# Graph attention layer followed by a hyperbolic graph layer

A Trainium2 kernel in raw Bass, and a series of changes to it. Each change is traced through the code, then its result is given.

Each engine has its own program, and semaphores order them; ScalarE and VectorE queues are strict FIFO, as the Trainium skill's page "PSUM — Partial Sum Buffer" states. After normalisation and projections, a flag read from `fast` picks a fast or a general branch of the attention. In the fast branch pair `s` of `HT` is the tiles `s` and `s + HT`, and its work is spread over neighbouring steps: PE forms scores, DVE adds the adjacency and takes row maxima, ACT exponentiates and puts row sums in `esum`, PE turns and weighs the values, and DVE's `tile_out` scales by `tot`, adds `x` and centres. Buffers indexed by `par` alternate between two slots, while `adjU` has one slot whose two column halves the sync engine reloads separately. A second layer then multiplies the centred rows by a weight, maps them to points and averages them over the adjacency.

## The inputs

The reference program's inputs, by name, type and shape:

~~~text
x: float32 [4096, 256]
adj: float32 [4096, 4096]
L0_gnn_ptr: int32 [33]
L0_gnn_Wq: float32 [256, 256]
L0_gnn_bq: float32 [256]
L0_gnn_Wk: float32 [256, 256]
L0_gnn_bk: float32 [256]
L0_gnn_Wv: float32 [256, 256]
L0_gnn_bv: float32 [256]
L1_gnn_W: float32 [256, 256]
~~~

## The kernel

This version passes the check below. Parts that the changes do not touch are left out, as marked.

~~~python
import concourse.bass as bass
from concourse import mybir
from contextlib import ExitStack
F32 = mybir.dt.float32
BF16 = mybir.dt.bfloat16
F32R = mybir.dt.float32r
I32 = mybir.dt.int32
ALU = mybir.AluOpType
ACT = mybir.ActivationFunctionType
AX = mybir.AxisListType
P = 128
LN_EPS = 1e-5
FAR = -1.0e6
FLOOR = 1e-20
EPS = 1e-10
CLIP = 1.0 - 1e-7
TINY_ARG = 0.25
PUSHED_OUT = 1.0e30
UPPER_BANK = (5, 0)
POINT_FUNCTIONS = [(ACT.Sqrt, 0), (ACT.Sqrt, 1), (ACT.Sqrt, 2), (ACT.Ln, 5), (ACT.Tanh, 3)]
FINISH_FUNCTIONS = [(ACT.Sqrt, 0), (ACT.Sqrt, 1), (ACT.Ln, 5), (ACT.Tanh, 2), (ACT.Sqrt, 1), (ACT.Ln, 5),
                    (ACT.Sqrt, 1), (ACT.Tanh, 1)]
def graph_layers_kernel(nc, x, adj, ptr, Wq, bq, Wk, bk, Wv, bv, W, out):
    N, D = x.shape
    T = N // P
    HT = T // 2
    KD = D // P
    CH = 512
    BPC = CH // P
    NG = N // CH
    HALF = N // 2
    HC = HALF // CH
    NPTR = ptr.shape[0]
    XW = D + 2
    HALF_SCALE = 0.5 / float(D) ** 0.5
# ... lines 36 to 41 left out
    with ctx:
        def sb(name, shape, dt=F32):
            return ctx.enter_context(nc.sbuf_tensor(name, shape, dt))
        def sem(name):
            return ctx.enter_context(nc.semaphore(name))
        x1_dram = nc.dram_tensor("x1_scratch", [N, D], F32, kind="Internal").ap()
# ... lines 48 to 98 left out
        def place(name, shape, where, offset=0, dt=F32):
            return nc.alloc_sbuf_tensor_at(name, shape, dt, offset=region[where] + offset)
# ... lines 101 to 108 left out
        def place_small(name, shape, dt=F32):
            words = 1
            for n in shape[1:]:
                words *= n
            first = next(small)
            for _ in range(words // P - 1):
                next(small)
            return place(name, shape, "small", first, dt)
# ... lines 117 to 158 left out
        bank = [ctx.enter_context(nc.psum_tensor(f"bank{i}", [P, CH], F32)) for i in range(8)]
# ... lines 160 to 181 left out
        s_key_lo = sem("upper_keys_low_ready")
        s_v_ps = sem("values_in_psum")
        s_v = sem("values_copied")
        s_window = sem("adj_upper_window_in")
        s_beside = sem("adj_upper_rest_in")
        s_adjL = [sem("adj_lower_in0"), sem("adj_lower_in1")]
        s_xt = [sem("x_pair_in0"), sem("x_pair_in1")]
        s_x1_out = sem("x1_stored")
        s_q = sem("queries_staged")
        s_qk = sem("scores_in_psum")
        s_qk_used = sem("scores_read")
        s_seen = sem("waits_carried_for_reduces")
        s_sync_seen = sem("waits_carried_for_addresses")
        s_maxU = sem("upper_maximum_ready")
        s_maxL = sem("lower_maximum_ready")
        s_expU = sem("upper_exp_done")
        s_own = sem("own_exp_done")
        s_own_m = sem("own_exp_masked")
        s_expL = sem("lower_exp_done")
        s_pT_ps = sem("exp_turned")
        s_pT = sem("turned_exp_copied")
        s_pv = sem("group_of_values_summed")
        s_x1 = sem("x1_ready")
        s_cent = sem("centred_ready")
        s_csq = sem("centred_squared")
        s_cT_ps = sem("centred_turned")
        s_cT = sem("centred_copied")
        s_mx_ps = sem("product_in_psum")
        s_mx = sem("product_copied")
        g_adj = sem("general_adj_in")
        g_qk = sem("general_scores_in_psum")
# ... lines 213 to 233 left out
        def wait(eng, s, value):
            if not isinstance(value, int) or value > 0:
                eng.wait_ge(s, value)
        def always(eng):
            eng.wait_ge(s_ident, 3)
        def pipeline(eng, n, step, peel=1):
            for s in range(peel):
                step(s, s % 2)
            with eng.Fori(0, (n - 2 * peel) // 2) as i:
                step(2 * i + peel, peel % 2)
                step(2 * i + peel + 1, 1 - peel % 2)
            for s in range(n - peel, n):
                step(s, s % 2)
        def is_step(s, value):
            return isinstance(s, int) and s == value
        def after(s, value):
            return not isinstance(s, int) or s > value
        def turns(s, par):
            return 16 * ((s - par) // 2 + 1) if isinstance(s, int) else s * 8 - 8 * par + 16
        block = ctx.enter_context(nc.Block())
        @block.sync
        def _(sp):
# ... lines 256 to 266 left out
            def x_group(g, par):
                sp.wait_ge(s_hT_ps, g - 1)
                sp.dma_start(xin[:, par], x_g[g]).then_inc(s_xin[par], 16)
# ... lines 270 to 272 left out
            def x_pair(s, par, view):
                wait(sp, s_x1, 2 * s - 2)
                sp.dma_start(xt[:, par], view[s]).then_inc(s_xt[par], 16)
            def x1_store(s, view):
                sp.wait_ge(s_x1, 2 * s + 2)
                sp.dma_start(view[s], x1[:, :, :]).then_inc(s_x1_out, 16)
            def mean_adj(t):
                sp.dma_start(adjL[:, t % 2], adj_t[t]).then_inc(d_adj[t % 2], 16)
            sp.wait_ge(s_fast, 1)
            flag = sp.value_load(fast[0:1, 0:1], min_val=0, max_val=1)
            with sp.If(flag > 0):
                sp.dma_start(adjU[:, HALF:N], adj_t[HT][:, HALF:N]).then_inc(s_window, 16)
                sp.dma_start(adjU[:, 0:HALF], adj_t[HT][:, 0:HALF]).then_inc(s_beside, 16)
                sp.dma_start(adjL[:, 0], adj_t[0]).then_inc(s_adjL[0], 16)
                sp.wait_ge(s_v_ps, 2 * NG)
                def step(s, par):
                    if not is_step(s, HT - 1):
                        sp.wait_ge(s_qk_used, (HC + 1) * s + HC)
                        sp.dma_start(adjU[:, HALF:N], adj_t[s + HT + 1][:, HALF:N]).then_inc(s_window, 16)
                        wait(sp, s_expL, s)
                        sp.dma_start(adjL[:, 1 - par], adj_t[s + 1]).then_inc(s_adjL[1 - par], 16)
                    if after(s, 1):
                        x1_store(s - 2, x1_halves)
                    x_pair(s, par, x_halves)
                    if not is_step(s, HT - 1):
                        sp.wait_ge(s_expU, s + 1)
                        sp.sem_inc(s_sync_seen, 1)
                        sp.dma_start(adjU[:, 0:HALF], adj_t[s + HT + 1][:, 0:HALF]).then_inc(s_beside, 16)
                pipeline(sp, HT, step, 2)
                x1_store(HT - 2, x1_halves)
                sp.wait_ge(s_expL, HT)
                mean_adj(0)
                mean_adj(1)
                x1_store(HT - 1, x1_halves)
            with sp.Else():
                sp.wait_ge(s_v_ps, 2 * NG)
                def pair(s, par):
                    x_pair(s, par, x_pairs)
                    for slot in range(2):
                        n = 2 * s + slot
                        wait(sp, s_pT_ps, n * NG)
                        sp.dma_start(adjL[:, 0], adj_t[n]).then_inc(g_adj, 16)
                    x1_store(s, x1_pairs)
# ... lines 316 to 321 left out
            def mean_adj_next(t, par):
                sp.wait_ge(d_t_ps, NG * t + NG)
                sp.dma_start(adjL[:, par], adj_t[t + 2]).then_inc(d_adj[par], 16)
# ... lines 325 to 337 left out
        def _(pool):
# ... lines 339 to 347 left out
            def stage(t):
                always(pool)
                pool.tensor_copy(q_hi[:, :, :].rearrange("p k c -> p (k c)"), qx[:, t, 0:D])
                pool.drain()
                pool.tensor_tensor(q_lo[:, :, :].rearrange("p k c -> p (k c)"), qx[:, t, 0:D],
                                   q_hi[:, :, :].rearrange("p k c -> p (k c)").bitcast(F32), ALU.subtract)\
                    .then_inc(s_q, 1)
            def stage_low(t):
                always(pool)
                pool.tensor_copy(q_low[:, :, :].rearrange("p k c -> p (k c)"), qx[:, t, 0:D]).then_inc(s_q, 1)
            with pool.If(flag > 0):
                def stage_pair(s):
                    wait(pool, s_qk, (HC + 1) * s)
                    stage(s + HT)
                    stage_low(s)
                def step(s, par):
                    if not is_step(s, HT - 1):
                        stage_pair(s + 1)
                    pool.wait_ge(s_own, s + 1)
                    always(pool)
                    pool.tensor_tensor(own[:, par, :], own[:, par, :], same[:, par, :], ALU.mult).then_inc(s_own_m, 1)
# ... lines 369 to 371 left out
                def pair(s, par):
                    for slot in range(2):
                        n = 2 * s + slot
                        wait(pool, g_qk, NG * n)
                        stage(n)
                        stage_low(n)
                pipeline(pool, HT, pair)
        @block.tensor
        def _(pe):
# ... lines 381 to 393 left out
            def turn_h(g, par):
                pe.wait_ge(s_norm, g + 1)
                wait(pe, s_hT, KD * g)
                for k in range(KD):
                    for j in range(BPC):
                        last = pe.transpose(bank[k][:, j * P:(j + 1) * P], xin[:, par, j, k * P:(k + 1) * P],
                                            ident[:, :])
                last.then_inc(s_hT_ps, 1)
            def three(dst, a, b, a_cols, b_cols, k_first=True, k_last=True):
                for n, (i, j) in enumerate(((0, 0), (0, 1), (1, 0))):
                    last = pe.matmul(dst, a[i][a_cols], b[j][b_cols], start=(k_first and n == 0),
                                     stop=(k_last and n == 2))
                return last
            hT_parts, wT_parts = (hT_hi, hT_lo), (wT_hi, wT_lo)
            every = slice(None)
            def project(g, par):
                pe.wait_ge(s_hT, KD * (g + 1))
                for w in range(2):
                    for h in range(KD):
                        i = w * KD + h
                        wait(pe, s_kq, 4 * g + i - 3)
                        if w == 1 and g > NG // 2:
                            pe.wait_ge(s_key_lo, KD * (g - NG // 2 - 1) + h + 1)
                        for k in range(KD):
# ... lines 418 to 440 left out
            def turn_cent(s):
                pe.wait_ge(s_cent, 2 * s + 2)
                wait(pe, s_mx, s)
                for slot in range(2):
                    for k in range(KD):
                        last = pe.transpose(bank[7][:, (slot * KD + k) * P:(slot * KD + k + 1) * P],
                                            cent[:, slot, k * P:(k + 1) * P], ident[:, :])
                last.then_inc(s_cT_ps, 1)
            def product(s):
                pe.wait_ge(s_cT, s + 1)
                for slot in range(2):
                    for k in range(KD):
                        last = pe.matmul(bank[7][:, slot * D:(slot + 1) * D], centT[:, slot, k, :], w1[:, k, :],
                                         start=(k == 0), stop=(k == KD - 1))
                last.then_inc(s_mx_ps, 1)
            flag = pe.value_load(fast[0:1, 0:1], min_val=0, max_val=1)
            with pe.If(flag > 0):
                def scores_of(s, par):
                    pe.wait_ge(s_q, 2 * s + 2)
                    for c in range(HC + 1):
                        b = 1 + (par * (HC + 1) + c) % 2
                        wait(pe, s_qk_used, (HC + 1) * s + c - 1)
                        for k in range(KD):
                            if c < HC:
                                last = three(bank[b][:, :], q_parts, keysU_parts, (every, k, every),
                                             (every, k, slice(c * CH, (c + 1) * CH)), k == 0, k == KD - 1)
                            else:
                                last = pe.matmul(bank[b][:, 0:P], q_low[:, k, :], keysL_t[:, k, s, :],
                                                 start=(k == 0), stop=(k == KD - 1))
                        last.then_inc(s_qk, 1)
                def turn(s, par, c):
                    b = (par * (HC + 1) + c) % 2
                    if c == 0:
                        pe.wait_ge(s_expU, s + 1)
                    if c == HC:
                        pe.wait_ge(s_own_m, s + 1)
                    wait(pe, s_pT, (HC + 1) * s + c - 1)
                    if c < HC:
                        for j in range(BPC):
                            last = pe.transpose(bank[3 + b][:, j * P:(j + 1) * P],
                                                scores[:, par, (c * BPC + j) * P:(c * BPC + j + 1) * P], ident[:, :])
                    else:
                        last = pe.transpose(bank[3 + b][:, 0:P], own[:, par, :], ident[:, :])
                    last.then_inc(s_pT_ps, 1)
                def weigh(s, par, c):
                    b = (par * (HC + 1) + c) % 2
                    pe.wait_ge(s_pT, (HC + 1) * s + c + 1)
                    if c < HC:
                        if c == 0:
                            wait(pe, s_x1, 2 * s - 2)
                        for j in range(BPC):
                            last = pe.matmul(bank[UPPER_BANK[par]][:, 0:D], probT[:, b, j, :],
                                             values[:, HT + c * BPC + j, :],
                                             start=(c == 0 and j == 0), stop=(c == HC - 1 and j == BPC - 1))
                    else:
                        wait(pe, s_x1, 2 * s)
                        last = pe.matmul(bank[6][:, 0:D], probT[:, b, 0, :], values[:, s, :], start=True, stop=True)
                    last.then_inc(s_pv, 1)
                def step(s, par):
                    if not is_step(s, HT - 1):
                        scores_of(s + 1, 1 - par)
                    turn(s, par, 0)
                    turn(s, par, 1)
                    if after(s, 1):
                        product(s - 2)
                    for c in range(HC + 1):
                        weigh(s, par, c)
                        if c + 2 <= HC:
                            turn(s, par, c + 2)
                    if after(s, 0):
                        turn_cent(s - 1)
                scores_of(0, 0)
                pipeline(pe, HT, step, 2)
                product(HT - 2)
                turn_cent(HT - 1)
                product(HT - 1)
            with pe.Else():
                def pair(s, par):
                    for slot in range(2):
                        n = 2 * s + slot
                        pe.wait_ge(s_q, 2 * n + 2)
                        for c in range(NG):
                            wait(pe, g_qk_used, NG * n + c - 1)
                            for k in range(KD):
                                if c < NG // 2:
                                    last = pe.matmul(bank[1 + c % 2][:, :], q_low[:, k, :],
                                                     keysL[:, k, c * CH:(c + 1) * CH], start=(k == 0),
                                                     stop=(k == KD - 1))
                                else:
                                    cu = c - NG // 2
                                    last = three(bank[1 + c % 2][:, :], q_parts, keysU_parts, (every, k, every),
                                                 (every, k, slice(cu * CH, (cu + 1) * CH)), k == 0, k == KD - 1)
                            last.then_inc(g_qk, 1)
                        pe.wait_ge(g_mask, n + 1)
                        for c in range(NG):
                            wait(pe, s_pT, NG * n + c - 1)
                            for j in range(BPC):
                                last = pe.transpose(bank[3 + c % 2][:, j * P:(j + 1) * P],
                                                    adjL[:, 0, (c * BPC + j) * P:(c * BPC + j + 1) * P], ident[:, :])
                            last.then_inc(s_pT_ps, 1)
                            pe.wait_ge(s_pT, NG * n + c + 1)
                            if c == 0:
                                wait(pe, s_x1, n - 1)
                            for j in range(BPC):
                                last = pe.matmul(bank[5 + slot][:, 0:D], probT[:, c % 2, j, :],
                                                 values[:, c * BPC + j, :],
                                                 start=(c == 0 and j == 0), stop=(c == NG - 1 and j == BPC - 1))
                            last.then_inc(s_pv, 1)
                    turn_cent(s)
                    product(s)
                pipeline(pe, HT, pair)
            pe.wait_ge(s_mx, HT)
            def turn_adj(t, par, g):
                if g == 0:
                    pe.wait_ge(d_adj[par], turns(t, par))
                wait(pe, d_lo, NG * t + g - 3)
                for j in range(BPC):
                    last = pe.transpose(bank[g % 4][:, j * P:(j + 1) * P],
                                        adjL[:, par, (g * BPC + j) * P:(g * BPC + j + 1) * P], ident[:, :])
                last.then_inc(d_t_ps, 1)
            def mean_part(t, par, g):
                if g == 0:
                    wait(pe, d_nom, t - 1)
                if is_step(t, 0):
                    pe.wait_ge(s_lo, BPC * (g + 1))
                pe.wait_ge(d_lo, NG * t + g + 1)
                for j in range(BPC):
                    last = three(bank[4 + par][:, 0:XW], (adjT_hi, adjT_lo), (X_hi, X_lo), (every, g % 4, j, every),
                                 (every, g * BPC + j, every), g == 0 and j == 0, g == NG - 1 and j == BPC - 1)
                last.then_inc(d_mm, 1)
            def mean_tile(t, par):
                for g in range(NG):
                    turn_adj(t, par, g)
                    if g >= 2:
                        mean_part(t, par, g - 2)
                    elif after(t, 0):
                        mean_part(t - 1, 1 - par, NG - 2 + g)
# ... lines 578 to 582 left out
        def _(act):
# ... lines 584 to 589 left out
            def deviation(g):
                act.wait_ge(s_var, g + 1)
                act.activation(rstd[:, :], mv[:, :, 1], ACT.Sqrt, bias=ln_eps[:, 0:1]).then_inc(s_std, 1)
            def relu_h(g, par):
                act.wait_ge(s_hT_ps, g + 1)
                wait(act, s_v_ps, 2 * g - 2)
                for k in range(KD):
                    act.activation(hT_hi[:, par, k, :], bank[k][:, :], ACT.Relu).then_inc(s_hT_hi, 1)
            def keys_queries(g):
                for w in range(2):
                    for h in range(KD):
# ... lines 601 to 603 left out
                        if w == 0:
                            ins = act.activation(qx_v[:, g, :, h * P:(h + 1) * P],
                                                 src.rearrange("p (j c) -> p j c", j=BPC), ACT.Identity,
                                                 bias=bqk[:, 0, h:h + 1], scale=HALF_SCALE)
                        elif gu < 0:
                            ins = act.activation(keysL[:, h, g * CH:(g + 1) * CH], src, ACT.Identity,
                                                 bias=bqk[:, 1, h:h + 1])
                        else:
                            ins = act.activation(keysU_hi[:, h, gu * CH:(gu + 1) * CH], src, ACT.Identity,
                                                 bias=bqk[:, 1, h:h + 1])
                        ins.then_inc(s_kq, 1)
            def project(g, par):
                if g < NG - 1:
                    deviation(g + 1)
                keys_queries(g)
                if g < NG - 1:
                    relu_h(g + 1, 1 - par)
# ... lines 621 to 625 left out
            def cent_copy(s):
                act.wait_ge(s_cT_ps, s + 1)
                act.copy(centT[:, :, :, :].rearrange("p s k c -> p (s k c)"), bank[7][:, :]).then_inc(s_cT, 1)
            def cent_squares(s, tiles):
                act.wait_ge(s_cent, 2 * s + 2)
                always(act)
                for slot in range(2):
                    last = act.activation(junk[:, slot], cent[:, slot], ACT.Square, accum_out=sq2[:, slot:slot + 1])
                last.then_inc(s_csq, 1)
                act.drain()
                for slot in range(2):
                    act.copy(cent_sq[:, bass.ds(tiles[slot], 1)], sq2[:, slot:slot + 1])
            def product_out(s, tiles, place_of):
                act.wait_ge(s_mx_ps, s + 1)
                always(act)
                for slot in range(2):
                    act.activation(junk[:, 2 + slot], bank[7][:, slot * D:(slot + 1) * D], ACT.Square,
                                   accum_out=sq2[:, 2 + slot:3 + slot])
                act.copy(place_of[:, :, s, 0:D], bank[7][:, :].rearrange("p (h d) -> p h d", h=2)).then_inc(s_mx, 1)
                act.drain()
                for slot in range(2):
                    act.copy(mx_sq[:, bass.ds(tiles[slot], 1)], sq2[:, 2 + slot:3 + slot])
            act.wait_ge(s_fast, 1)
            flag = act.value_load(fast[0:1, 0:1], min_val=0, max_val=1)
            with act.If(flag > 0):
                def exp_upper(s, par):
                    act.wait_ge(s_maxU, s + 1)
                    act.activation(adjU[:, 0:HALF], adjU[:, 0:HALF], ACT.Exp, scale=2.0 * FAR,
                                   bias=neg_top[:, par, 1:2], accum_out=esum[:, par, 1, 0:1])
                    act.activation(scores[:, par, :], scores[:, par, :], ACT.Exp, scale=2.0,
                                   bias=neg_top[:, par, 1:2], accum_out=esum[:, par, 1, 1:2]).then_inc(s_expU, 1)
                def exp_lower(s, par):
                    act.wait_ge(s_maxL, s + 1)
                    act.activation(own[:, par, :], own[:, par, :], ACT.Exp, scale=2.0,
                                   bias=neg_top[:, par, 0:1], accum_out=esum[:, par, 0, 1:2]).then_inc(s_own, 1)
                    act.activation(adjL[:, par], adjL[:, par], ACT.Exp, scale=2.0 * FAR,
                                   bias=neg_top[:, par, 0:1], accum_out=esum[:, par, 0, 0:1]).then_inc(s_expL, 1)
                def step(s, par):
                    for c in range(HC + 1):
                        if c == 2 and after(s, 1):
                            product_out(s - 2, (s - 2, s - 2 + HT), qx_halves)
                        b = (par * (HC + 1) + c) % 2
                        width = CH if c < HC else P
                        act.wait_ge(s_pT_ps, (HC + 1) * s + c + 1)
                        wait(act, s_pv, (HC + 1) * s + c - 1)
                        act.copy(probT[:, b].rearrange("p j c -> p (j c)")[:, 0:width], bank[3 + b][:, 0:width])\
                           .then_inc(s_pT, 1)
                    if after(s, 0):
                        cent_copy(s - 1)
                    if not is_step(s, HT - 1):
                        exp_upper(s + 1, 1 - par)
                    if after(s, 0):
                        cent_squares(s - 1, (s - 1, s - 1 + HT))
                    if not is_step(s, HT - 1):
                        exp_lower(s + 1, 1 - par)
                exp_upper(0, 0)
                exp_lower(0, 0)
                pipeline(act, HT, step, 2)
                product_out(HT - 2, (HT - 2, T - 2), qx_halves)
                cent_copy(HT - 1)
                cent_squares(HT - 1, (HT - 1, T - 1))
                product_out(HT - 1, (HT - 1, T - 1), qx_halves)
            with act.Else():
                def pair(s, par):
                    for slot in range(2):
                        n = 2 * s + slot
                        act.wait_ge(g_max, n + 1)
                        act.activation(adjL[:, 0, :], adjL[:, 0, :], ACT.Exp, scale=2.0, bias=neg_top[:, par, slot:slot + 1],
                                       accum_out=esum[:, par, slot, 0:1]).then_inc(g_exp, 1)
                        for c in range(NG):
                            act.wait_ge(s_pT_ps, NG * n + c + 1)
                            wait(act, s_pv, NG * n + c - 1)
                            act.copy(probT[:, c % 2].rearrange("p j c -> p (j c)"), bank[3 + c % 2][:, :])\
                               .then_inc(s_pT, 1)
                    cent_copy(s)
                    cent_squares(s, (2 * s, 2 * s + 1))
                    product_out(s, (2 * s, 2 * s + 1), qx_pairs)
# ... lines 703 to 705 left out
            def function(fn, dst, src):
                done[0] += 1
                act.wait_ge(s_f, done[0])
                act.activation(dst[:, :], src[:, :], fn).then_inc(s_fa, 1)
# ... lines 710 to 712 left out
            def points_high(g):
                for t in range(g * BPC, (g + 1) * BPC):
                    act.activation(X_hi[:, t, 0:D], qx[:, t, 0:D], ACT.Copy, scale=v[8][:, t:t + 1]).then_inc(s_hi, 1)
            def mean_tile(t, par):
                for g in range(NG):
                    if is_step(t, 0):
                        points_high(g)
                    act.wait_ge(d_t_ps, NG * t + g + 1)
                    wait(act, d_mm, NG * t + g - 3)
                    act.copy(adjT_hi[:, g % 4].rearrange("p j c -> p (j c)"), bank[g % 4][:, :]).then_inc(d_hi, 1)
                    if g == 3 and after(t, 0):
                        mean_out(t - 1, 1 - par)
                    if g == 7 and after(t, 0):
                        mean_squares(t - 1, 1 - par)
            def mean_out(t, par):
                act.wait_ge(d_mm, NG * t + NG)
                act.copy(nom[:, par, :], bank[4 + par][:, 0:XW]).then_inc(d_nom, 1)
            def mean_squares(t, par):
                act.wait_ge(d_r, t + 1)
                act.activation(junk[:, 0], nom[:, par, 0:D], ACT.Square, scale=rec[:, par:par + 1],
                               accum_out=sq2[:, 0:1])
                act.activation(junk[:, 1], res[:, t, :], ACT.Square, accum_out=sq2[:, 1:2])
                act.drain()
                act.copy(tm_sq[:, bass.ds(t, 1)], sq2[:, 0:1])
                act.copy(r_sq[:, bass.ds(t, 1)], sq2[:, 1:2])
# ... lines 738 to 745 left out
        def _(dve):
# ... lines 747 to 784 left out
            def normalise(g, par):
                if isinstance(g, int):
                    dve.wait_ge(s_xin[par], 16 * (g // 2 + 1))
                else:
                    dve.wait_ge(s_xin[par], g * 8 - 8 * par + 16)
                for j in range(BPC):
# ... lines 791 to 795 left out
                dve.wait_ge(s_std, g + 1)
                dve.reciprocal(rstd[:, :], rstd[:, :])
                dve.drain()
                for j in range(BPC):
# ... lines 800 to 802 left out
            def low_h(g, par):
                for k in range(KD):
                    dve.wait_ge(s_hT_hi, KD * g + k + 1)
                    dve.scalar_tensor_tensor(out=hT_lo[:, par, k, :], in0=bank[k][:, :], scalar=0.0,
                                             in1=hT_hi[:, par, k, :].bitcast(F32), op0=ALU.max,
                                             op1=ALU.subtract).then_inc(s_hT, 1)
            def project(g, par):
# ... lines 810 to 812 left out
                if gu >= 0:
                    for h in range(KD):
                        dve.wait_ge(s_kq, 4 * g + KD + h + 1)
                        dve.scalar_tensor_tensor(out=keysU_lo[:, h, gu * CH:(gu + 1) * CH], in0=bank[2 + KD + h][:, :],
                                                 scalar=bqk[:, 1, h:h + 1],
                                                 in1=keysU_hi[:, h, gu * CH:(gu + 1) * CH].bitcast(F32),
                                                 op0=ALU.add, op1=ALU.subtract).then_inc(s_key_lo, 1)
                if g < NG - 1:
                    low_h(g + 1, 1 - par)
                for b in range(2):
                    dve.wait_ge(s_v_ps, 2 * g + b + 1)
                    dve.tensor_tensor(val_v[:, g, 2 * b:2 * b + 2, :], bank[6 + b][:, :].rearrange("p (j d) -> p j d", j=2),
                                      bv_row[:, :, :], ALU.add).then_inc(s_v, 1)
            for n in range(3):
                dve.wait_ge(s_wt_hi, n + 1)
                dve.tensor_tensor(wT_lo[:, n].rearrange("p k d -> p (k d)"), bank[n][:, :],
                                  wT_hi[:, n].rearrange("p k d -> p (k d)").bitcast(F32), ALU.subtract)\
                   .then_inc(s_wt, 1)
            normalise(0, 0)
            low_h(0, 0)
            for g in range(NG):
                project(g, g % 2)
            def tile_out(groups, s, par, slot, t, b, one_sum):
                dve.wait_ge(s_pv, groups)
                if one_sum:
                    dve.reciprocal(tot[:, slot:slot + 1], esum[:, par, slot, 0:1])
                else:
                    dve.tensor_tensor(tot[:, slot:slot + 1], esum[:, par, slot, 0:1], esum[:, par, slot, 1:2], ALU.add)
                    dve.drain()
                    dve.reciprocal(tot[:, slot:slot + 1], tot[:, slot:slot + 1])
                dve.drain()
                dve.wait_ge(s_xt[par], turns(s, par))
                wait(dve, s_x1_out, 16 * s)
                dve.scalar_tensor_tensor(out=x1[:, slot], in0=bank[b][:, 0:D], scalar=tot[:, slot:slot + 1],
                                         in1=xt[:, par, slot], op0=ALU.mult, op1=ALU.add).then_inc(s_x1, 1)
                dve.drain()
                dve.bn_stats(bn1[:, :], x1[:, slot])
                dve.drain()
                dve.bn_aggr(mv1[:, :], bn1[:, :])
                dve.drain()
                dve.tensor_copy(var_all[:, bass.ds(t, 1)], mv1[:, 1:2])
                wait(dve, s_cT_ps, s)
                wait(dve, s_csq, s)
                dve.tensor_scalar(cent[:, slot], x1[:, slot], mv1[:, 0:1], 0.0, ALU.subtract, ALU.max).then_inc(s_cent, 1)
            dve.wait_ge(s_grow, NG)
            flag = dve.value_load(fast[0:1, 0:1], min_val=0, max_val=1)
            with dve.If(flag > 0):
                def scores_upper(s, par):
                    dve.wait_ge(s_window, 16 * s + 16)
                    wait(dve, s_pT_ps, (HC + 1) * (s - 2) + HC)
                    for c in range(HC):
                        dve.wait_ge(s_qk, (HC + 1) * s + c + 1)
                        dve.sem_inc(s_seen, 1)
                        dve.tensor_tensor_reduce(out=scores[:, par, c * CH:(c + 1) * CH],
                                                 in0=adjU[:, HALF + c * CH:HALF + (c + 1) * CH],
                                                 in1=bank[1 + (par * (HC + 1) + c) % 2][:, :], scale=1.0,
                                                 scalar=-3.0e38, op0=ALU.add, op1=ALU.max,
                                                 accum_out=mx[:, c:c + 1]).then_inc(s_qk_used, 1)
                def scores_lower(s, par):
                    wait(dve, s_own_m, s - 1)
                    dve.tensor_scalar(same[:, par, :], graph_t[:, s, :], graph_col[:, bass.ds(s, 1)], None, ALU.is_equal)
                    dve.drain()
                    dve.tensor_scalar(factor[:, :], same[:, par, :], 1.0 - FAR, FAR, ALU.mult, ALU.add)
                    dve.wait_ge(s_qk, (HC + 1) * s + HC + 1)
                    dve.tensor_tensor(near_part[:, :], same[:, par, :], bank[1 + (par * (HC + 1) + HC) % 2][:, 0:P],
                                      ALU.mult).then_inc(s_qk_used, 1)
                def maximum(par, slot, done):
                    dve.drain()
                    dve.scalar_tensor_tensor(out=top[:, :], in0=least[:, :], scalar=FAR, in1=top[:, :],
                                             op0=ALU.mult, op1=ALU.max)
                    dve.drain()
                    dve.tensor_scalar(neg_top[:, par, slot:slot + 1], top[:, :], -2.0, None, ALU.mult).then_inc(done, 1)
                def maximum_upper(s, par):
                    dve.wait_ge(s_beside, 16 * s + 16)
                    dve.tensor_reduce(least[:, :], adjU[:, 0:HALF], AX.X, ALU.min)
                    dve.tensor_reduce(top[:, :], mx[:, 0:HC], AX.X, ALU.max)
                    maximum(par, 1, s_maxU)
                def maximum_lower(s, par):
                    dve.wait_ge(s_adjL[par], turns(s, par))
                    dve.tensor_tensor(far_part[:, :], adjL_t[:, par, s, :], factor[:, :], ALU.mult)
                    dve.drain()
                    dve.tensor_copy(adjL_t[:, par, s, :], pushed[:, :])
                    dve.drain()
                    wait(dve, s_pT_ps, (HC + 1) * (s - 1))
                    dve.sem_inc(s_seen, 1)
                    dve.tensor_tensor_reduce(out=own[:, par, :], in0=far_part[:, :], in1=near_part[:, :], scale=1.0,
                                             scalar=-3.0e38, op0=ALU.add, op1=ALU.max, accum_out=top[:, :])
                    dve.tensor_reduce(least[:, :], adjL[:, par], AX.X, ALU.min)
                    maximum(par, 0, s_maxL)
                def tiles_out(s, par):
                    tile_out((HC + 1) * s + HC, s, par, 1, s + HT, UPPER_BANK[par], False)
                    tile_out((HC + 1) * s + HC + 1, s, par, 0, s, 6, False)
                def step(s, par):
                    if not is_step(s, HT - 1):
                        scores_upper(s + 1, 1 - par)
                        scores_lower(s + 1, 1 - par)
                    if after(s, 0):
                        tiles_out(s - 1, 1 - par)
                    if not is_step(s, HT - 1):
                        maximum_upper(s + 1, 1 - par)
                        maximum_lower(s + 1, 1 - par)
                scores_upper(0, 0)
                scores_lower(0, 0)
                maximum_upper(0, 0)
                maximum_lower(0, 0)
                pipeline(dve, HT, step, 2)
                tiles_out(HT - 1, 1)
            with dve.Else():
                def pair(s, par):
                    for slot in range(2):
                        n = 2 * s + slot
                        dve.wait_ge(g_adj, 16 * n + 16)
                        for c in range(NG):
                            cols = slice(c * CH, (c + 1) * CH)
                            dve.tensor_scalar(mask_c[:, :], graph_row[:, cols], graph_col[:, bass.ds(n, 1)], None, ALU.is_equal)
                            dve.drain()
                            dve.tensor_scalar(factor_c[:, :], mask_c[:, :], 1.0 - FAR, FAR, ALU.mult, ALU.add)
                            dve.wait_ge(g_qk, NG * n + c + 1)
                            dve.tensor_tensor(near_c[:, :], mask_c[:, :], bank[1 + c % 2][:, :], ALU.mult).then_inc(g_qk_used, 1)
                            dve.drain()
                            dve.tensor_tensor(adjL[:, 0, cols], adjL[:, 0, cols], factor_c[:, :], ALU.mult)
                            dve.drain()
                            dve.tensor_tensor_reduce(out=adjL[:, 0, cols], in0=adjL[:, 0, cols], in1=near_c[:, :], scale=1.0,
                                                     scalar=-3.0e38, op0=ALU.add, op1=ALU.max, accum_out=mx[:, c:c + 1])
                            dve.drain()
                        dve.tensor_reduce(top[:, :], mx[:, 0:NG], AX.X, ALU.max)
                        dve.drain()
                        dve.tensor_scalar(neg_top[:, par, slot:slot + 1], top[:, :], -2.0, None, ALU.mult).then_inc(g_max, 1)
                        dve.wait_ge(g_exp, n + 1)
                        for c in range(NG):
                            cols = slice(c * CH, (c + 1) * CH)
                            dve.tensor_scalar(mask_c[:, :], graph_row[:, cols], graph_col[:, bass.ds(n, 1)], None, ALU.is_equal)
                            dve.drain()
                            dve.tensor_tensor(adjL[:, 0, cols], adjL[:, 0, cols], mask_c[:, :], ALU.mult)
                            dve.drain()
                        dve.drain().then_inc(g_mask, 1)
                        tile_out(NG * n + NG, s, par, slot, n, 5 + slot, True)
# ... lines 950 to 952 left out
            def function(last):
                last.then_inc(s_f, 1)
                asked[0] += 1
                dve.wait_ge(s_fa, asked[0])
            def ts(o, a, s1, s2, op0, op1=ALU.bypass):
                last = dve.tensor_scalar(o, a, s1, s2, op0, op1) if s2 is not None else dve.tensor_scalar(o, a, s1, None, op0)
                return last
            def tt(o, a, b, op):
                return dve.tensor_tensor(o, a, b, op)
            def artanh(o, a, t1, t2, t3, fn):
                ts(t1, a, -1.0, 1.0, ALU.mult, ALU.add)
                ts(t2, a, 1.0, None, ALU.add)
                dve.drain()
                dve.reciprocal(t1, t1)
                dve.drain()
                fn(tt(t1, t1, t2, ALU.mult))
# ... lines 969 to 971 left out
                for c in (11, 9, 7, 5, 3):
                    dve.drain()
                    dve.scalar_tensor_tensor(out=t3, in0=t3, scalar=1.0 / c, in1=t2, op0=ALU.add, op1=ALU.mult)
                dve.drain()
                dve.scalar_tensor_tensor(out=t3, in0=t3, scalar=1.0, in1=a, op0=ALU.add, op1=ALU.mult)
                ts(t1, t1, 0.5, None, ALU.mult)
                ts(t2, a, TINY_ARG, None, ALU.is_lt)
# ... lines 979 to 982 left out
                dve.drain()
                tt(o, t1, t3, ALU.add)
                dve.drain()
            V = [a[:, :] for a in v]
# ... lines 987 to 1033 left out
            def points_low(g):
                for t in range(g * BPC, (g + 1) * BPC):
                    dve.wait_ge(s_hi, t + 1)
                    dve.scalar_tensor_tensor(out=X_lo[:, t, 0:D], in0=qx[:, t, 0:D], scalar=v[8][:, t:t + 1],
                                             in1=X_hi[:, t, 0:D].bitcast(F32), op0=ALU.mult,
                                             op1=ALU.subtract).then_inc(s_lo, 1)
# ... lines 1040 to 1123 left out
_INS = ["x", "adj", "L0_gnn_ptr", "L0_gnn_Wq", "L0_gnn_bq", "L0_gnn_Wk", "L0_gnn_bk", "L0_gnn_Wv", "L0_gnn_bv",
        "L1_gnn_W"]
def kernel(**inputs):
# ... lines 1127 to 1132 left out
    for name in _INS:
        a = _np.ascontiguousarray(inputs[name])
        arrays[f"in_{name}"] = a
        args.append(nc.dram_tensor(f"in_{name}", a.shape, _mybir.dt.from_np(a.dtype), kind="ExternalInput").ap())
    shape = inputs["x"].shape
    args.append(nc.dram_tensor("out_x", shape, _mybir.dt.float32, kind="ExternalOutput").ap())
# ... lines 1139 to 1142 left out
~~~

## The check

Each version is built for the chip and then run in the instruction-level simulator with its race detector on. The run must end, and the outputs must be finite and agree with the reference within bounds. A version can fail by a data race (a PSUM bank conflict among them), a semaphore race, a deadlock, NaN or inf, wrong values, a read of memory that it has not written, or a refusal by the build. The simulator fills memory that was never written with NaN and refuses most reads of bytes that still belong to an earlier tile.

## Change 1, to the kernel above

~~~diff
--- before.py
+++ after.py
@@ -194,6 +194,7 @@
         s_sync_seen = sem("waits_carried_for_addresses")
         s_maxU = sem("upper_maximum_ready")
         s_maxL = sem("lower_maximum_ready")
+        s_expB = sem("upper_rest_exp_done")
         s_expU = sem("upper_exp_done")
         s_own = sem("own_exp_done")
         s_own_m = sem("own_exp_masked")
@@ -648,10 +649,11 @@
             act.wait_ge(s_fast, 1)
             flag = act.value_load(fast[0:1, 0:1], min_val=0, max_val=1)
             with act.If(flag > 0):
-                def exp_upper(s, par):
+                def exp_upper_rest(s, par):
                     act.wait_ge(s_maxU, s + 1)
                     act.activation(adjU[:, 0:HALF], adjU[:, 0:HALF], ACT.Exp, scale=2.0 * FAR,
-                                   bias=neg_top[:, par, 1:2], accum_out=esum[:, par, 1, 0:1])
+                                   bias=neg_top[:, par, 1:2], accum_out=esum[:, par, 1, 0:1]).then_inc(s_expB, 1)
+                def exp_upper(s, par):
                     act.activation(scores[:, par, :], scores[:, par, :], ACT.Exp, scale=2.0,
                                    bias=neg_top[:, par, 1:2], accum_out=esum[:, par, 1, 1:2]).then_inc(s_expU, 1)
                 def exp_lower(s, par):
@@ -670,14 +672,17 @@
                         wait(act, s_pv, (HC + 1) * s + c - 1)
                         act.copy(probT[:, b].rearrange("p j c -> p (j c)")[:, 0:width], bank[3 + b][:, 0:width])\
                            .then_inc(s_pT, 1)
+                        if c == 2 and not is_step(s, HT - 1):
+                            exp_upper_rest(s + 1, 1 - par)
+                        if c == 3 and not is_step(s, HT - 1):
+                            exp_upper(s + 1, 1 - par)
                     if after(s, 0):
                         cent_copy(s - 1)
-                    if not is_step(s, HT - 1):
-                        exp_upper(s + 1, 1 - par)
                     if after(s, 0):
                         cent_squares(s - 1, (s - 1, s - 1 + HT))
                     if not is_step(s, HT - 1):
                         exp_lower(s + 1, 1 - par)
+                exp_upper_rest(0, 0)
                 exp_upper(0, 0)
                 exp_lower(0, 0)
                 pipeline(act, HT, step, 2)
@@ -836,11 +841,7 @@
                 dve.wait_ge(s_pv, groups)
                 if one_sum:
                     dve.reciprocal(tot[:, slot:slot + 1], esum[:, par, slot, 0:1])
-                else:
-                    dve.tensor_tensor(tot[:, slot:slot + 1], esum[:, par, slot, 0:1], esum[:, par, slot, 1:2], ALU.add)
                     dve.drain()
-                    dve.reciprocal(tot[:, slot:slot + 1], tot[:, slot:slot + 1])
-                dve.drain()
                 dve.wait_ge(s_xt[par], turns(s, par))
                 wait(dve, s_x1_out, 16 * s)
                 dve.scalar_tensor_tensor(out=x1[:, slot], in0=bank[b][:, 0:D], scalar=tot[:, slot:slot + 1],
@@ -899,23 +900,32 @@
                                              scalar=-3.0e38, op0=ALU.add, op1=ALU.max, accum_out=top[:, :])
                     dve.tensor_reduce(least[:, :], adjL[:, par], AX.X, ALU.min)
                     maximum(par, 0, s_maxL)
+                def sums(s, par):
+                    dve.wait_ge(s_expL, s + 1)
+                    dve.tensor_tensor(tot[:, :], esum[:, par, :, 0], esum[:, par, :, 1], ALU.add)
+                    dve.drain()
+                    dve.reciprocal(tot[:, :], tot[:, :])
+                    dve.drain()
                 def tiles_out(s, par):
                     tile_out((HC + 1) * s + HC, s, par, 1, s + HT, UPPER_BANK[par], False)
                     tile_out((HC + 1) * s + HC + 1, s, par, 0, s, 6, False)
                 def step(s, par):
+                    if after(s, 0):
+                        sums(s - 1, 1 - par)
                     if not is_step(s, HT - 1):
                         scores_upper(s + 1, 1 - par)
                         scores_lower(s + 1, 1 - par)
+                        maximum_upper(s + 1, 1 - par)
                     if after(s, 0):
                         tiles_out(s - 1, 1 - par)
                     if not is_step(s, HT - 1):
-                        maximum_upper(s + 1, 1 - par)
                         maximum_lower(s + 1, 1 - par)
                 scores_upper(0, 0)
                 scores_lower(0, 0)
                 maximum_upper(0, 0)
                 maximum_lower(0, 0)
                 pipeline(dve, HT, step, 2)
+                sums(HT - 1, 1)
                 tiles_out(HT - 1, 1)
             with dve.Else():
                 def pair(s, par):
~~~

The change splits `exp_upper` in two inside ACT's copy loop, moves `maximum_upper` ahead of `tiles_out`, and computes `tot` in a new `sums` at the start of each DVE step after the first. Two things are to be checked: whether `sums(s - 1, 1 - par)` reads `esum` complete and before `exp_upper_rest(s + 1, 1 - par)` overwrites it, and whether the earlier waits on `s_maxU` leave the engines free of a cycle.

`sums(s - 1, 1 - par)` waits for `s_expL` at s. That increment sits on the second activation of `exp_lower(s - 1, 1 - par)`, the last of the four ACT instructions that fill the pair's words of `esum`, and ACT's queue is strict FIFO, so all four words are in. `exp_upper_rest(s + 1, 1 - par)` reuses one of them after `s_maxU` reaches s + 2. `maximum_upper(s + 1, 1 - par)` gives that count in the same DVE step, behind `sums` and its two drains, so the read comes first. `tiles_out(s - 1, 1 - par)` uses `tot` before the next `sums`, and `sums(HT - 1, 1)` serves the last pair.

ACT stands at `c == 2` of step s until that count. DVE gets there with `s_expL` at s, `s_own_m` at s, PE's `scores_of(s + 1, 1 - par)`, and `s_window` and `s_beside` at 16 * (s + 2). The sync engine issues the second of these loads after `s_expU` at s + 1 and `s_x1` at 2s - 2, both from step s - 1 or earlier. PE's scores open its step s, and Pool's queries for them follow `s_own` at s. No link needs ACT past `c == 2`, so no cycle closes.

Verdict: it passes the check.

Result: the version passed the check.

## Change 2, to the kernel above

~~~diff
--- before.py
+++ after.py
@@ -194,6 +194,7 @@
         s_sync_seen = sem("waits_carried_for_addresses")
         s_maxU = sem("upper_maximum_ready")
         s_maxL = sem("lower_maximum_ready")
+        s_expB = sem("upper_rest_exp_done")
         s_expU = sem("upper_exp_done")
         s_own = sem("own_exp_done")
         s_own_m = sem("own_exp_masked")
@@ -295,7 +296,7 @@
                         x1_store(s - 2, x1_halves)
                     x_pair(s, par, x_halves)
                     if not is_step(s, HT - 1):
-                        sp.wait_ge(s_expU, s + 1)
+                        sp.wait_ge(s_expB, s + 1)
                         sp.sem_inc(s_sync_seen, 1)
                         sp.dma_start(adjU[:, 0:HALF], adj_t[s + HT + 1][:, 0:HALF]).then_inc(s_beside, 16)
                 pipeline(sp, HT, step, 2)
@@ -648,10 +649,11 @@
             act.wait_ge(s_fast, 1)
             flag = act.value_load(fast[0:1, 0:1], min_val=0, max_val=1)
             with act.If(flag > 0):
-                def exp_upper(s, par):
+                def exp_upper_rest(s, par):
                     act.wait_ge(s_maxU, s + 1)
                     act.activation(adjU[:, 0:HALF], adjU[:, 0:HALF], ACT.Exp, scale=2.0 * FAR,
-                                   bias=neg_top[:, par, 1:2], accum_out=esum[:, par, 1, 0:1])
+                                   bias=neg_top[:, par, 1:2], accum_out=esum[:, par, 1, 0:1]).then_inc(s_expB, 1)
+                def exp_upper(s, par):
                     act.activation(scores[:, par, :], scores[:, par, :], ACT.Exp, scale=2.0,
                                    bias=neg_top[:, par, 1:2], accum_out=esum[:, par, 1, 1:2]).then_inc(s_expU, 1)
                 def exp_lower(s, par):
@@ -670,14 +672,17 @@
                         wait(act, s_pv, (HC + 1) * s + c - 1)
                         act.copy(probT[:, b].rearrange("p j c -> p (j c)")[:, 0:width], bank[3 + b][:, 0:width])\
                            .then_inc(s_pT, 1)
+                        if c == 2 and not is_step(s, HT - 1):
+                            exp_upper_rest(s + 1, 1 - par)
+                        if c == 3 and not is_step(s, HT - 1):
+                            exp_upper(s + 1, 1 - par)
                     if after(s, 0):
                         cent_copy(s - 1)
-                    if not is_step(s, HT - 1):
-                        exp_upper(s + 1, 1 - par)
                     if after(s, 0):
                         cent_squares(s - 1, (s - 1, s - 1 + HT))
                     if not is_step(s, HT - 1):
                         exp_lower(s + 1, 1 - par)
+                exp_upper_rest(0, 0)
                 exp_upper(0, 0)
                 exp_lower(0, 0)
                 pipeline(act, HT, step, 2)
~~~

The change splits `exp_upper` into two functions called inside ACT's copy loop and gates the reload of `adjU[:, 0:HALF]` on the new `s_expB`. Two things are to be checked: whether `maximum_upper(s + 1, 1 - par)`, still after `tiles_out`, can finish while ACT waits for `s_maxU` in the loop, and whether `esum[:, 1 - par]` is read by `tile_out` before ACT overwrites it.

ACT stands at `c == 2` of step s until `s_maxU` is s + 2, and DVE runs `tiles_out(s - 1, 1 - par)` before `maximum_upper(s + 1, 1 - par)`. That `tiles_out` waits for `s_pv` up to (HC + 1) * s and `s_cT_ps` at s - 1, both from PE's step s - 1, for `s_csq` at s - 1 from ACT's step s - 1, and for `s_x1_out` at 16 * (s - 1), whose store needs `s_x1` at 2s - 2 from DVE's step s - 1. `maximum_upper` then asks for `s_beside` at 16 * (s + 2), a load released by `s_expB` at s + 1, the increment of `exp_upper_rest(s, par)` in ACT's step s - 1. ACT's whole share lies before its wait, so the wait is met, and the reload follows the instruction that last used those rows.

`tile_out` reads `esum[:, 1 - par]` in its `ALU.add`. The increment that frees `exp_upper_rest(s + 1, 1 - par)` is on the last instruction of `maximum_upper`, behind `tiles_out` and several drains. `exp_upper` follows in ACT's FIFO, and `exp_lower` waits for the still later `s_maxL`. Every overwrite comes after the reads.

Verdict: it passes the check.

Result: the version passed the check.

## Change 3, on top of change 1

~~~diff
--- before.py
+++ after.py
@@ -296,7 +296,7 @@
                         x1_store(s - 2, x1_halves)
                     x_pair(s, par, x_halves)
                     if not is_step(s, HT - 1):
-                        sp.wait_ge(s_expU, s + 1)
+                        sp.wait_ge(s_expB, s + 1)
                         sp.sem_inc(s_sync_seen, 1)
                         sp.dma_start(adjU[:, 0:HALF], adj_t[s + HT + 1][:, 0:HALF]).then_inc(s_beside, 16)
                 pipeline(sp, HT, step, 2)
@@ -915,7 +915,6 @@
                     if not is_step(s, HT - 1):
                         scores_upper(s + 1, 1 - par)
                         scores_lower(s + 1, 1 - par)
-                        maximum_upper(s + 1, 1 - par)
                     if after(s, 0):
                         tiles_out(s - 1, 1 - par)
                     if not is_step(s, HT - 1):
~~~

The change makes the sync engine wait on `s_expB` before reloading `adjU[:, 0:HALF]` and deletes the call of `maximum_upper(s + 1, 1 - par)` from the DVE `step`. Two things are to be checked: whether `s_maxU` reaches the value each `exp_upper_rest` waits for, and whether the reload of `adjU[:, 0:HALF]` comes after all uses of the old rows.

`maximum_upper` increments `s_maxU` once per call, and the call left is `maximum_upper(0, 0)`, so the count ends at 1. `exp_upper_rest(1, 1)` in ACT's step 0 asks for 2 and cannot proceed. The first reload waits for `exp_upper_rest(0, 0)`, which ran after `maximum_upper(0, 0)` had read the old rows, so that place is ordered.

DVE meets another fault first. In step 0 `after(s, 0)` is false, so `scores_lower(1, 1)` is followed directly by `maximum_lower(1, 1)`. `scores_lower` writes `factor[:, :]` after its one drain and issues the `near_part` multiply; `maximum_lower` opens with the `far_part` multiply, which reads `factor`. The two drains of the deleted call stood between them, and the wait on `s_adjL[par]` covers a DMA only.

This stretch needs loads, Pool's queries and PE's scores, nothing from the halted ACT, so it is reached before the engines come to rest. The Trainium skill's page on VectorE says that, in the cases measured, one intervening instruction removes such a stale read, and `near_part` intervenes, so this read alone might not be stale on a chip. The race detector sees no order between write and read.

Verdict: it fails with a data race.

Result: the version failed with a data race.

~~~text
RaceCondition: Single-core race (core 0)
READ(factor_63) without proper synchronization with prior op WRITE(factor_63) which is DVE instruction #244, but this READ is only synchronized with DVE instructions through #243.
Prior Instruction I-5608 : DVE TensorScalarPtr out=[dt.float32@factor_63_set:[[128, 128], [1, 128]]] in=[dt.float32@same_62_set+128:[[256, 128], [1, 128]], 1000001, -1000000] op0=AluOpType.mult reverse0=False op1=AluOpType.add reverse1=False apply_transpose=False is_tensor_scalar_addr=False is_scalar_tensor_tensor=False is_tensor_tensor_scan=False negate_second_output=False 
Current Instruction I-5612 : DVE TensorTensor wait:S[adj_lower_in1]>=16 out=[dt.float32@far_part_64_set:[[128, 128], [1, 128]]] in=[dt.float32@adjL_77_set+4224:[[8192, 128], [1, 128]], dt.float32@factor_63_set:[[128, 128], [1, 128]]] op=AluOpType.mult 
~~~

## Change 4, on top of change 1

~~~diff
--- before.py
+++ after.py
@@ -296,7 +296,7 @@
                         x1_store(s - 2, x1_halves)
                     x_pair(s, par, x_halves)
                     if not is_step(s, HT - 1):
-                        sp.wait_ge(s_expU, s + 1)
+                        sp.wait_ge(s_expB, s + 1)
                         sp.sem_inc(s_sync_seen, 1)
                         sp.dma_start(adjU[:, 0:HALF], adj_t[s + HT + 1][:, 0:HALF]).then_inc(s_beside, 16)
                 pipeline(sp, HT, step, 2)
@@ -925,7 +925,6 @@
                 maximum_upper(0, 0)
                 maximum_lower(0, 0)
                 pipeline(dve, HT, step, 2)
-                sums(HT - 1, 1)
                 tiles_out(HT - 1, 1)
             with dve.Else():
                 def pair(s, par):
~~~

The change makes the sync engine wait on `s_expB` before reloading `adjU[:, 0:HALF]` and deletes the call `sums(HT - 1, 1)` after the DVE pipeline. Two things are to be checked: whether the reload is ordered after the last access to the old `adjU[:, 0:HALF]`, and whether `tot` holds the reciprocals of the last pair of tiles when `tiles_out(HT - 1, 1)` reads it.

`exp_upper_rest(s, par)` carries `.then_inc(s_expB, 1)` and is the instruction that reads and rewrites `adjU[:, 0:HALF]`. It waits for `s_maxU`, so the `least` reduction of `maximum_upper(s, par)` over those columns is done by then. `exp_upper` works on `scores`, and PE's `turn` on `scores` and `own`. With `s_expB` at s + 1 the old rows have no user left, and the reload is ordered.

In the fast branch `tot` is filled by `sums(s - 1, 1 - par)` at the head of step s. Steps run from 0 to HT - 1, so the calls cover pairs 0 to HT - 2, and the last is `sums(HT - 2, 0)` in step HT - 1, used there by `tiles_out(HT - 2, 0)`. After the pipeline `tiles_out(HT - 1, 1)` reads the same two columns, while the call that would have read `esum[:, 1]` for pair HT - 1 is gone.

`tot` is written and drained, so no access is refused. The 2 * P rows of tiles T - 1 and HT - 1 hold unnormalised weighted sums and are multiplied by the reciprocals of tiles T - 2 and HT - 2, which makes their `x1` wrong.

Verdict: it gives wrong values.

Result: the version gave wrong values.

~~~text
output 0 (4096, 256): relative error 1.346e-01 (under 2e-2 is asked for); farthest at (2002, 187): -21.96501922607422 for -0.2466113269329071
~~~

## Change 5, on top of change 2

~~~diff
--- before.py
+++ after.py
@@ -296,7 +296,7 @@
                         x1_store(s - 2, x1_halves)
                     x_pair(s, par, x_halves)
                     if not is_step(s, HT - 1):
-                        sp.wait_ge(s_expB, s + 1)
+                        sp.wait_ge(s_expU, s + 1)
                         sp.sem_inc(s_sync_seen, 1)
                         sp.dma_start(adjU[:, 0:HALF], adj_t[s + HT + 1][:, 0:HALF]).then_inc(s_beside, 16)
                 pipeline(sp, HT, step, 2)
~~~

The change makes the sync engine wait on `s_expU` again, in place of `s_expB`, before it reloads `adjU[:, 0:HALF]`. Two things are to be checked: whether `s_expU` at `s + 1` implies that `exp_upper_rest` has finished with `adjU[:, 0:HALF]`, and whether the second half, `exp_upper`, can finish without needing anything the sync engine issues after that wait.

In ACT's step s - 1, `exp_upper_rest(s, par)` follows the copy of `c == 2` and `exp_upper(s, par)` follows the copy of `c == 3`; for pair 0 both stand before the pipeline in that order. The `s_expU` increment is on `exp_upper`, and ScalarE's queue is strict FIFO. At s + 1 the earlier instruction has therefore finished reading and rewriting `adjU[:, 0:HALF]`, and `maximum_upper(s, par)` had read the rows before `s_maxU` released it. The reload follows both.

`exp_upper(s, par)` stands behind the copy of `c` = 3 in step s - 1, which needs PE's `turn(s - 1, 3)` and `weigh(s - 1, 1)`, and behind `s_maxU` at s + 1. DVE gives that count in its step s - 1 from `s_window` and `s_beside` at 16 * (s + 1), both loaded in the sync engine's step s - 1. Its `tiles_out(s - 2)` needs `s_x1_out` at 16 * (s - 2), a store issued in that sync step too. The load behind the wait raises `s_beside` to 16 * (s + 2), which DVE first asks for in step s. No link runs from that load back to `exp_upper(s, par)`.

Verdict: it passes the check.

Result: the version passed the check.

## Change 6, on top of change 1

~~~diff
--- before.py
+++ after.py
@@ -296,7 +296,7 @@
                         x1_store(s - 2, x1_halves)
                     x_pair(s, par, x_halves)
                     if not is_step(s, HT - 1):
-                        sp.wait_ge(s_expU, s + 1)
+                        sp.wait_ge(s_expB, s + 1)
                         sp.sem_inc(s_sync_seen, 1)
                         sp.dma_start(adjU[:, 0:HALF], adj_t[s + HT + 1][:, 0:HALF]).then_inc(s_beside, 16)
                 pipeline(sp, HT, step, 2)
@@ -456,10 +456,12 @@
                 last.then_inc(s_mx_ps, 1)
             flag = pe.value_load(fast[0:1, 0:1], min_val=0, max_val=1)
             with pe.If(flag > 0):
-                def scores_of(s, par):
+                def scores_of(s, par, with_product=False):
                     pe.wait_ge(s_q, 2 * s + 2)
                     for c in range(HC + 1):
                         b = 1 + (par * (HC + 1) + c) % 2
+                        if c == 2 and with_product:
+                            product(s - 3)
                         wait(pe, s_qk_used, (HC + 1) * s + c - 1)
                         for k in range(KD):
                             if c < HC:
@@ -499,10 +501,10 @@
                     last.then_inc(s_pv, 1)
                 def step(s, par):
                     if not is_step(s, HT - 1):
-                        scores_of(s + 1, 1 - par)
+                        scores_of(s + 1, 1 - par, after(s, 1))
                     turn(s, par, 0)
                     turn(s, par, 1)
-                    if after(s, 1):
+                    if is_step(s, HT - 1):
                         product(s - 2)
                     for c in range(HC + 1):
                         weigh(s, par, c)
@@ -910,10 +912,11 @@
                     tile_out((HC + 1) * s + HC, s, par, 1, s + HT, UPPER_BANK[par], False)
                     tile_out((HC + 1) * s + HC + 1, s, par, 0, s, 6, False)
                 def step(s, par):
+                    if not is_step(s, HT - 1):
+                        scores_upper(s + 1, 1 - par)
                     if after(s, 0):
                         sums(s - 1, 1 - par)
                     if not is_step(s, HT - 1):
-                        scores_upper(s + 1, 1 - par)
                         scores_lower(s + 1, 1 - par)
                         maximum_upper(s + 1, 1 - par)
                     if after(s, 0):
~~~

The change gates the `adjU[:, 0:HALF]` reload on `s_expB`, moves `product` into `scores_of` for all but the last step, and puts `scores_upper` ahead of `sums`. Two things are to be checked: whether `s_cT` can reach `product(s - 3)`'s wait while PE stands inside `scores_of`, and whether `sums` still reads `esum` before `exp_upper_rest` overwrites that half.

In PE's step s, `scores_of(s + 1, 1 - par, after(s, 1))` issues `product(s - 2)` at `c == 2`, which waits for `s_cT` at s - 1. `cent_copy(s - 2)` gives that in ACT's step s - 1, after `turn_cent(s - 2)`, the last work of PE's step s - 1, and after copies fed by that same PE step. The exponentials in ACT's step s - 1 need `s_maxU` at s + 1, from DVE's step s - 1. All of it lies behind PE's position, so the wait is met. Steps 2 to HT - 2 issue products 0 to HT - 4, step HT - 1 issues HT - 3, and the tail issues the last two.

DVE's step s now opens with `scores_upper(s + 1, 1 - par)`, which writes `scores` and `mx`, not `esum`. `sums(s - 1, 1 - par)` follows with `s_expL` at s and two drains, and only then does `maximum_upper(s + 1, 1 - par)` bring `s_maxU` to s + 2, the count `exp_upper_rest(s + 1, 1 - par)` waits for. The read precedes the overwrite. The reload waits for `s_expB` at s + 1, the increment on the instruction that last uses those columns.

Verdict: it passes the check.

Result: the version passed the check.
